# Relational graph layers: on-chip edge sort, gather, aggregation and layer norm

A Trainium2 kernel in raw Bass, and a series of changes to it. Each change is traced through the code, then its result is given.

VectorE builds one-hot rows from the edge lists and TensorE sums them in PSUM, which sorts the edges into tiles of 128 grouped by destination window. For every layer, TensorE transposes `X` window by window into `xt_ps` and multiplies it by the weights, ScalarE copies the results through `xt` and `hout`, and SP stores `hout` into a DRAM table. GpSimd gathers table rows into the 13-slot ring `msg`, TensorE multiplies each tile by a one-hot matrix `emat` (scaled by `weight` after the first layer), and VectorE adds the product to the tile's window of `acc`. VectorE and ScalarE then do layer norm, activation and residual chunk by chunk, while the next layer's products begin. All order between engines comes from hand-written semaphores; in the layers most counts name the last finished window, tile or chunk.

## The inputs

The reference program's inputs, by name, type and shape:

~~~text
x: float32 [3125, 256]
src: int32 [100000]
dst: int32 [100000]
edge_type_4: int32 [100000]
L0_gnn_W: float32 [256, 256]
L1_gnn_weights: float32 [4, 4, 256, 256]
L1_gnn_roots: float32 [4, 256, 256]
L1_gnn_biases: float32 [4, 256]
L1_gnn_ln_gamma: float32 [4, 256]
L1_gnn_ln_beta: float32 [4, 256]
~~~

## The kernel

This version passes the check below.

~~~python
import concourse.bass as bass
from concourse import mybir
from contextlib import ExitStack
def build_program(nc, x, src, dst, etype, w0, weights, roots, biases, gammas, betas, out,
                  h0_table, h_table, inv_dram):
    f32, f16, i32 = mybir.dt.float32, mybir.dt.float16, mybir.dt.int32
    ALU = mybir.AluOpType
    ACT = mybir.ActivationFunctionType
    AXX = mybir.AxisListType.X
    N, D = x.shape
    E = src.shape[0]
    L, R = weights.shape[0], weights.shape[1]
    P = 128
    NW = -(-N // P)
    TAIL = N - (NW - 1) * P
    NPAD = NW * P
    KT = D // P
    EP = 125
    EC = E // EP
    assert EP * EC == E
    NT = (E + NW * (P - 1)) // P
    HALF = 13
    BODY = 2 * HALF
    NG = NT // BODY
    assert NG * BODY == NT
    MT = NT + HALF
    RING = HALF
    NPS = 4
    SR, SU = 4, 8
    HB = NT // 2
    assert HB * 2 == NT and HB <= 512 and EC % SU == 0
    CW = 5
    NC = NW // CW
    CD = CW * D
    EPS = 1e-5
    LOWBITS = 9
    LOW = 1 << LOWBITS
    ctx = ExitStack()
    with ctx:
        def sb(name, shape, dt=f32):
            return ctx.enter_context(nc.sbuf_tensor(name, shape, dt))
        def sem(name):
            return ctx.enter_context(nc.semaphore(name))
        ident = sb("ident", [P, P])
        ones = sb("ones", [P, P])
        before = sb("before", [EP, EP])
        iota = sb("iota", [P, R * P])
        iota16 = sb("iota16", [P, NT], f16)
        zeros16 = sb("zeros16", [P, 512], f16)
        g_src = sb("g_src", [P, NT], i32)
        g_rel = sb("g_rel", [P, NT], i32)
        node = sb("node", [P, MT])
        key = sb("key", [P, NT])
        weight = sb("weight", [P, MT])
        win_f = sb("win_f", [P, NT])
        win_i = sb("win_i", [1, NT], i32)
        dis = sb("dis", [P, NW])
        X = sb("X", [P, NW * D])
        arena = sb("arena", [P, 12800 + 6400])
        X1 = arena[:, 0:NW * D]
        expo = arena[:, 6400:6400 + CD]
        acc = arena[:, 12800:12800 + NW * D]
        inv_b = arena[:, 0:R * NPAD]
        msg = sb("msg", [P, RING, D])
        idx = sb("idx", [P, BODY], i32)
        emat = sb("emat", [P, BODY, P])
        found = sb("found", [P, 2, R, P], f16)
        w0_sb = sb("w0_sb", [P, KT, D])
        w_sb = sb("w_sb", [P, KT, R, D])
        root_sb = sb("root_sb", [P, KT, D])
        bias_sb = sb("bias_sb", [1, D])
        gamma_sb = sb("gamma_sb", [P, D])
        beta_sb = sb("beta_sb", [P, D])
        xt = sb("xt", [P, 2, D])
        hout = sb("hout", [P, CW, R * D])
        stats = sb("stats", [P, NW, 6])
        mean = sb("mean", [P, NW])
        gap = sb("gap", [P, NW])
        sd = sb("sd", [P, NW])
        rstd = sb("rstd", [P, NW])
        nmr = sb("nmr", [P, NW])
        at = [0]
        def tmp(cols, dt=f32):
            a = arena[0:EP, at[0]:at[0] + cols]
            at[0] += cols
            return a if dt is f32 else a.bitcast(dt)
        src_i, dst_i, typ_i = tmp(EC, i32), tmp(EC, i32), tmp(EC, i32)
        t1_i, t2_i = tmp(EC, i32), tmp(EC, i32)
        d_hi, d_lo, val_a, val_b, rel_win = tmp(EC), tmp(EC), tmp(EC), tmp(EC), tmp(EC)
        pos, pos_hi, pos_lo = tmp(EC), tmp(EC), tmp(EC)
        hit, run, one_row = tmp(EC), tmp(EC), tmp(EC)
        tile_hot = tmp(SR * NT // 2, f16).rearrange("p (s n) -> p s n", s=SR)
        slot_a = tmp(SR * P // 2, f16).rearrange("p (s n) -> p s n", s=SR)
        slot_b = tmp(SR * P // 2, f16).rearrange("p (s n) -> p s n", s=SR)
        slot_d = tmp(SR * P // 2, f16).rearrange("p (s n) -> p s n", s=SR)
        rw_hot = tmp(SR * R * NW // 2, f16).rearrange("p (s n) -> p s n", s=SR)
        assert at[0] <= 19200
        a_i = msg[:, 0:4, :].rearrange("p a b -> p (a b)")[:, 0:NT].bitcast(i32)
        b_i = msg[:, 4:8, :].rearrange("p a b -> p (a b)")[:, 0:NT].bitcast(i32)
        c_i = msg[:, 8:12, :].rearrange("p a b -> p (a b)")[:, 0:NT].bitcast(i32)
        tot = sb("tot", [P, NW])
        n_tiles_i = sb("n_tiles_i", [P, NW], i32)
        n_tiles = sb("n_tiles", [P, NW])
        t_end = sb("t_end", [P, NW])
        t_start = sb("t_start", [P, NW])
        run0 = sb("run0", [P, NW])
        cnt = sb("cnt", [P, R * NW])
        inv = sb("inv", [P, R * NW])
        inv_t = sb("inv_t", [R * NW, P])
        deg = sb("deg", [P, NW])
        deg1 = sb("deg1", [P, NW])
        deg_s = sb("deg_s", [P, NW])
        banks = [ctx.enter_context(nc.psum_tensor(f"bank{i}", [P, 512], f32)) for i in range(8)]
        agg_ps = banks[0:NPS]
        xt_ps = banks[0:2]
        root_ps = banks[2:4]
        rel_ps = [banks[4:6], banks[6:8]]
        sa_ps, sb_ps, cnt_ps, misc_ps, inv_ps = banks[0:2], banks[2:4], banks[4], banks[5], banks[6]
        s_edges = sem("s_edges")
        s_x = sem("s_x")
        s_w0 = sem("s_w0")
        s_w = sem("s_w")
        s_gb = sem("s_gb")
        s_const = sem("s_const")
        s_pool = sem("s_pool")
        s_dve = sem("s_dve")
        s_tot = sem("s_tot")
        s_base = sem("s_base")
        s_hot = sem("s_hot")
        s_sort_mm = sem("s_sort_mm")
        s_sorted = sem("s_sorted")
        s_inv = sem("s_inv")
        s_inv_t = sem("s_inv_t")
        s_inv_s = sem("s_inv_s")
        s_inv_w = sem("s_inv_w")
        s_inv_b = sem("s_inv_b")
        s_deg = sem("s_deg")
        s_degs = sem("s_degs")
        s_dis = sem("s_dis")
        s_xpad = sem("s_xpad")
        s_tp = sem("s_tp")
        s_xt = sem("s_xt")
        s_hmm = sem("s_hmm")
        s_hev = sem("s_hev")
        s_hw = [sem(f"s_hw{j}") for j in range(CW)]
        s_idx = sem("s_idx")
        s_msg = [sem(f"s_msg{k}") for k in range(RING)]
        s_em = sem("s_em")
        s_mm = sem("s_mm")
        s_acc = sem("s_acc")
        s_stat = sem("s_stat")
        s_sd = sem("s_sd")
        s_rstd = sem("s_rstd")
        s_norm = sem("s_norm")
        s_min = sem("s_min")
        s_exp = sem("s_exp")
        s_xr = sem("s_xr")
        s_apart = sem("s_apart")
        s_out = sem("s_out")
        MM0 = BODY
        ACC0 = NPS
        block = ctx.enter_context(nc.Block())
        def cols(tensor, start, n):
            return tensor[:, bass.ds(start, n)]
        def apart(eng):
            eng.sem_inc(s_apart, 1)
        @block.sync
        def _(sp):
            for lst, at_ in ((src, src_i), (dst, dst_i), (etype, typ_i)):
                sp.dma_start(at_, lst.rearrange("(p t) -> p t", p=EP)).then_inc(s_edges, 16)
            xv = X[:, :].rearrange("p (w d) -> p w d", w=NW)
            sp.dma_start(xv[:, 0:NW - 1, :],
                         x[0:(NW - 1) * P, :].rearrange("(w p) d -> p w d", p=P)).then_inc(s_x, 16)
            sp.wait_ge(s_xpad, 1)
            sp.dma_start(xv[0:TAIL, NW - 1, :], x[(NW - 1) * P:N, :]).then_inc(s_x, 16)
            sp.dma_start(w0_sb[:, :, :], w0.rearrange("(k p) o -> p k o", p=P)).then_inc(s_w0, 16)
            def load_weights(l):
                for k in range(KT):
                    sp.dma_start(w_sb[:, k, :, :],
                                 weights[bass.ds(l, 1), :, k * P:(k + 1) * P, :]
                                 .rearrange("l r p o -> p (l r) o")).then_inc(s_w, 16)
                sp.dma_start(root_sb[:, :, :],
                             roots[bass.ds(l, 1), :, :].rearrange("l (k p) o -> p (l k) o", p=P)
                             ).then_inc(s_w, 16)
                sp.dma_start(bias_sb[:, :], biases[bass.ds(l, 1), :]).then_inc(s_w, 16)
            def load_affine(l):
                for v, to in ((gammas, gamma_sb), (betas, beta_sb)):
                    sp.dma_start(to[:, :], v[bass.ds(l, 1), :].to_broadcast([P, D])
                                 ).then_inc(s_gb, 16)
            load_weights(0)
            load_affine(0)
            sp.wait_ge(s_inv_s, 1)
            sp.dma_start(inv_dram[:, :], inv_t[:, :]).then_inc(s_inv_w, 16)
            sp.wait_ge(s_inv_w, 16)
            sp.dma_start(inv_b, inv_dram.rearrange("(a r) d -> a (r d)", a=1)
                         .to_broadcast([P, R * NPAD])).then_inc(s_inv_b, 16)
            h0_view = h0_table.rearrange("(w p) o -> w p o", p=P)
            h_view = h_table.rearrange("(r w p) o -> w p r o", r=R, p=P)
            def store_products(hq, first):
                with sp.Fori(0, NC) as c:
                    for j in range(CW):
                        sp.wait_ge(s_hev, hq * NW + c * CW + (j + 1))
                        if first:
                            sp.dma_start(h0_view[bass.ds(c * CW + j, 1), :, :]
                                         .rearrange("w p o -> (w p) o"),
                                         hout[:, j, 0:D]).then_inc(s_hw[j], 16)
                        else:
                            sp.dma_start(h_view[bass.ds(c * CW + j, 1), :, :, :]
                                         .rearrange("w p r o -> (w p) r o"),
                                         hout[:, j, :].rearrange("p (r o) -> p r o", r=R)
                                         ).then_inc(s_hw[j], 16)
            store_products(0, True)
            store_products(1, False)
            with sp.Fori(1, L) as q:
                sp.wait_ge(s_hmm, (q + 1) * NW)
                load_weights(q)
                store_products(q + 1, False)
                sp.wait_ge(s_xr, (q + 1) * NC)
                load_affine(q)
            ov = acc.rearrange("p (w d) -> p w d", w=NW)
            sp.wait_ge(s_norm, (L + 2) * NC)
            sp.dma_start(out[0:(NW - 1) * P, :].rearrange("(w p) d -> p w d", p=P),
                         ov[:, 0:NW - 1, :]).then_inc(s_out, 16)
            sp.dma_start(out[(NW - 1) * P:N, :], ov[0:TAIL, NW - 1, :]).then_inc(s_out, 16)
            sp.wait_ge(s_out, 32)
        @block.gpsimd
        def _(pool):
            pool.memset(X[:, (NW - 1) * D:NW * D], 0.0).then_inc(s_xpad, 1)
            pool.iota(iota[:, :], [[1, R * P]], base=0, channel_multiplier=0,
                      allow_small_or_imprecise_dtypes=True)
            pool.iota(iota16[:, :], [[1, NT]], base=0, channel_multiplier=0,
                      allow_small_or_imprecise_dtypes=True)
            pool.memset(zeros16[:, :], 0.0)
            pool.memset(ones[:, :], 1.0)
            pool.memset(before[:, :], 1.0).then_inc(s_pool, 1)
            pool.memset(ident[:, :], 0.0).then_inc(s_pool, 1)
            pool.wait_ge(s_pool, 1)
            pool.affine_select(out=before[:, :], in_=before[:, :], compare_op=ALU.is_gt, fill=0.0,
                               base=0, pattern=[[1, EP]], channel_multiplier=-1)
            pool.wait_ge(s_pool, 2)
            pool.affine_select(out=ident[:, :], in_=ident[:, :], compare_op=ALU.not_equal,
                               fill=1.0, base=0, pattern=[[-1, P]], channel_multiplier=1
                               ).then_inc(s_const, 1)
            def gather(q, table):
                for j in range(CW):
                    pool.wait_ge(s_hw[j], (q + 1) * (16 * NC))
                apart(pool)
                with pool.Fori(0, NG) as g:
                    for k in range(BODY):
                        if k % HALF == 0:
                            pool.wait_ge(s_idx, q * (2 * NG) + g * 2 + (k // HALF + 1))
                        pool.wait_ge(s_mm, q * NT + g * BODY + (MM0 + k + 1 - RING))
                        apart(pool)
                        pool.indirect_dma_start(
                            out=msg[:, k % RING, :], out_offset=None, in_=table[:, :],
                            in_offset=bass.IndirectOffsetOnAxis(ap=idx[:, k:k + 1], axis=0)
                        ).then_inc(s_msg[k % RING], 16)
            gather(0, h0_table)
            with pool.Fori(1, L) as q:
                gather(q, h_table)
            gather(L, h_table)
        @block.tensor
        def _(pe):
            pe.wait_ge(s_const, 1)
            pe.wait_ge(s_tot, 1)
            pe.matmul(misc_ps[0:EP, 0:NW], before[:, :], tot[0:EP, :], start=True, stop=True
                      ).then_inc(s_mm, MM0)
            pe.matmul(misc_ps[:, 64:64 + NW], ones[0:EP, :], tot[0:EP, :],
                      start=True, stop=True).then_inc(s_base, 1)
            sums = [(sa_ps[0], HB), (sa_ps[1], HB), (sb_ps[0], HB), (sb_ps[1], HB),
                    (cnt_ps, R * NW)]
            for ps, n in sums:
                mm = pe.matmul(ps[:, 0:n], zeros16[0:EP, 0:P], zeros16[0:EP, 0:n],
                               start=True, stop=False)
            mm.then_inc(s_sort_mm, SR)
            with pe.Fori(0, EC // SU) as i:
                for k in range(SU):
                    s = k % SR
                    pe.wait_ge(s_hot, i * SU + (k + 1))
                    for b in range(2):
                        hot = tile_hot[:, s, b * HB:(b + 1) * HB]
                        pe.matmul(sa_ps[b][:, 0:HB], slot_a[:, s, :], hot, start=False, stop=False)
                    for b in range(2):
                        hot = tile_hot[:, s, b * HB:(b + 1) * HB]
                        pe.matmul(sb_ps[b][:, 0:HB], slot_b[:, s, :], hot, start=False, stop=False)
                    pe.matmul(cnt_ps[:, 0:R * NW], slot_d[:, s, :], rw_hot[:, s, :],
                              start=False, stop=False).then_inc(s_sort_mm, 1)
            for ps, n in sums:
                mm = pe.matmul(ps[:, 0:n], zeros16[0:EP, 0:P], zeros16[0:EP, 0:n],
                               start=False, stop=True)
            mm.then_inc(s_sorted, 1)
            pe.wait_ge(s_inv, 1)
            pe.transpose(inv_ps[0:R * NW, 0:P], inv[:, :], ident[:, :]).then_inc(s_inv_t, 1)
            def transpose_window(hq, c, j):
                n = hq * NW + c * CW + j
                pe.wait_ge(s_xt, n if j == 0 else n - 1)
                for k in range(KT):
                    tp = pe.transpose(xt_ps[j % 2][:, k * P:(k + 1) * P],
                                      X[:, c * CD + j * D + k * P:c * CD + j * D + (k + 1) * P],
                                      ident[:, :])
                tp.then_inc(s_tp, 1)
            def multiply_window(hq, c, j, first):
                n = hq * NW + c * CW + j
                pe.wait_ge(s_xt, n + 1)
                pe.wait_ge(s_hev, n if j == 0 else n - 1)
                xk = [xt[:, j % 2, k * P:(k + 1) * P] for k in range(KT)]
                if first:
                    for k in range(KT):
                        mm = pe.matmul(rel_ps[j % 2][0][:, 0:D], xk[k], w0_sb[:, k, :],
                                       start=(k == 0), stop=(k == KT - 1))
                else:
                    for h in range(2):
                        for k in range(KT):
                            pe.matmul(rel_ps[j % 2][h][:, :], xk[k],
                                      w_sb[:, k, 2 * h:2 * h + 2, :].rearrange("p r o -> p (r o)"),
                                      start=(k == 0), stop=(k == KT - 1))
                    for k in range(KT):
                        pe.matmul(root_ps[j % 2][:, 0:D], xk[k], root_sb[:, k, :],
                                  start=(k == 0), stop=False)
                    mm = pe.matmul(root_ps[j % 2][:, 0:D], ones[0:1, :], bias_sb[:, :],
                                   start=False, stop=True)
                mm.then_inc(s_hmm, 1)
            def products(hq, first):
                if first:
                    pe.wait_ge(s_x, 32)
                    pe.wait_ge(s_w0, 16)
                    pe.wait_ge(s_dis, 1)
                else:
                    pe.wait_ge(s_w, hq * (16 * (KT + 2)))
                for c in range(NC):
                    if not first:
                        pe.wait_ge(s_xr, (hq - 1) * NC + c + 1)
                    transpose_window(hq, c, 0)
                    for j in range(CW):
                        if j + 1 < CW:
                            transpose_window(hq, c, j + 1)
                        multiply_window(hq, c, j, first)
            def aggregate(q):
                pe.wait_ge(s_hev, (q + 1) * NW)
                apart(pe)
                with pe.Fori(0, NG) as g:
                    for k in range(BODY):
                        pe.wait_ge(s_em, q * MT + g * BODY + (k + 1))
                        pe.wait_ge(s_msg[k % RING],
                                   (q * (2 * NG) + g * 2 + (k // RING + 1)) * 16)
                        lag = 2 if k < 2 else NPS
                        pe.wait_ge(s_acc, q * NT + g * BODY + (ACC0 + k + 1 - lag))
                        pe.matmul(agg_ps[k % NPS][:, 0:D], emat[:, k, :], msg[:, k % RING, :],
                                  start=True, stop=True).then_inc(s_mm, 1)
            products(0, True)
            aggregate(0)
            products(1, False)
            with pe.Fori(1, L) as q:
                aggregate(q)
                products(q + 1, False)
            aggregate(L)
        @block.scalar
        def _(act):
            act.wait_ge(s_deg, 1)
            act.activation(deg_s[:, :], deg1[:, :], ACT.Sqrt).then_inc(s_degs, 1)
            def copy_transpose(hq, c, j):
                n = hq * NW + c * CW + j
                act.wait_ge(s_tp, n + 1)
                act.wait_ge(s_hmm, n if j == 0 else n - 1)
                act.copy(xt[:, j % 2, :], xt_ps[j % 2][:, 0:D]).then_inc(s_xt, 1)
            def copy_products(hq, c, j, first):
                n = hq * NW + c * CW + j
                act.wait_ge(s_hmm, n + 1)
                act.wait_ge(s_hw[j], (hq * NC + c) * 16)
                if first:
                    act.activation(hout[:, j, 0:D], rel_ps[j % 2][0][:, 0:D], ACT.Identity,
                                   scale=cols(dis, c * CW + j, 1)).then_inc(s_hev, 1)
                else:
                    for h in range(2):
                        act.copy(hout[:, j, h * 2 * D:(h + 1) * 2 * D], rel_ps[j % 2][h][:, :])
                    act.copy(cols(acc, c * CD + j * D, D), root_ps[j % 2][:, 0:D]
                             ).then_inc(s_hev, 1)
            def copy_chunk(hq, c, first=False):
                copy_transpose(hq, c, 0)
                for j in range(CW):
                    if j + 1 < CW:
                        copy_transpose(hq, c, j + 1)
                    copy_products(hq, c, j, first)
            def copy_rows(q, table):
                with act.Fori(0, NG) as g:
                    for h in range(2):
                        act.wait_ge(s_mm, q * NT + g * BODY + (MM0 - HALF + h * HALF))
                        act.copy(idx[:, h * HALF:(h + 1) * HALF],
                                 cols(table, g * BODY + h * HALF, HALF)).then_inc(s_idx, 1)
            def root_of_variance(q):
                act.wait_ge(s_stat, q + 1)
                act.activation(sd[:, :], sd[:, :], ACT.Sqrt).then_inc(s_sd, 1)
                act.wait_ge(s_rstd, q + 1)
            def normalise(c, to):
                for j in range(CW):
                    a = act.activation(cols(to, c * CD + j * D, D), cols(acc, c * CD + j * D, D),
                                       ACT.Identity, bias=cols(nmr, c * CW + j, 1),
                                       scale=cols(rstd, c * CW + j, 1))
                a.then_inc(s_norm, 1)
            def exponentials(q, c):
                act.wait_ge(s_min, (q - 1) * NC + c + 1)
                act.activation(expo, expo, ACT.Exp).then_inc(s_exp, 1)
            act.wait_ge(s_dis, 1)
            with act.Fori(0, NC) as c:
                copy_chunk(0, c, True)
            copy_rows(0, g_src)
            root_of_variance(0)
            normalise(0, X)
            with act.Fori(1, NC) as c:
                normalise(c, X)
                copy_chunk(1, c - 1)
            copy_chunk(1, NC - 1)
            with act.Fori(1, L) as q:
                copy_rows(q, g_rel)
                root_of_variance(q)
                normalise(0, acc)
                normalise(1, acc)
                exponentials(q, 0)
                with act.Fori(2, NC) as c:
                    normalise(c, acc)
                    exponentials(q, c - 1)
                    copy_chunk(q + 1, c - 2)
                exponentials(q, NC - 1)
                copy_chunk(q + 1, NC - 2)
                copy_chunk(q + 1, NC - 1)
            copy_rows(L, g_rel)
            root_of_variance(L)
            normalise(0, acc)
            with act.Fori(1, NC) as c:
                normalise(c, acc)
                exponentials(L, c - 1)
            exponentials(L, NC - 1)
            root_of_variance(L + 1)
            with act.Fori(0, NC) as c:
                normalise(c, acc)
        @block.vector
        def _(dve):
            steps = [0]
            def done(ins, more=0):
                steps[0] += 1
                ins.then_inc(s_dve, 1)
                dve.wait_ge(s_dve, more + steps[0])
            dve.memset(one_row, 1.0)
            dve.wait_ge(s_edges, 48)
            dve.wait_ge(s_const, 1)
            done(dve.tensor_scalar(t1_i, dst_i, 7, None, ALU.arith_shift_right))
            dve.tensor_copy(d_hi, t1_i)
            done(dve.scalar_tensor_tensor(rel_win, typ_i, float(NW), t1_i, ALU.mult, ALU.add))
            done(dve.tensor_scalar(t1_i, dst_i, P - 1, None, ALU.bitwise_and))
            dve.tensor_copy(d_lo, t1_i)
            done(dve.tensor_scalar(t1_i, t1_i, 3, None, ALU.logical_shift_left))
            done(dve.tensor_scalar(t2_i, src_i, LOWBITS, None, ALU.arith_shift_right))
            done(dve.tensor_tensor(t1_i, t1_i, t2_i, ALU.bitwise_or))
            done(dve.tensor_scalar(val_b, t1_i, 1.0, None, ALU.add))
            done(dve.tensor_scalar(t2_i, src_i, LOW - 1, 2, ALU.bitwise_and,
                                   ALU.logical_shift_left))
            done(dve.tensor_tensor(t2_i, t2_i, typ_i, ALU.bitwise_or))
            dve.tensor_copy(val_a, t2_i)
            with dve.Fori(0, NW) as w:
                c = dve.tensor_scalar(hit, d_hi, iota[0:EP, bass.ds(w, 1)], None,
                                      ALU.is_equal, ALU.add, accum_out=tot[0:EP, bass.ds(w, 1)])
                c.then_inc(s_dve, 1)
                dve.wait_ge(s_dve, w + (steps[0] + 1))
            steps[0] += NW
            done(dve.memset(pos, 0.0))
            dve.sem_inc(s_tot, 1)
            dve.wait_ge(s_base, 1)
            done(dve.tensor_scalar(n_tiles_i[:, :], misc_ps[:, 64:64 + NW], float(P - 1), None,
                                   ALU.add))
            done(dve.tensor_scalar(n_tiles_i[:, :], n_tiles_i[:, :], 7, None,
                                   ALU.arith_shift_right))
            done(dve.tensor_copy(n_tiles[:, :], n_tiles_i[:, :]))
            done(dve.tensor_tensor_scan(t_end[:, :], ones[:, 0:NW], n_tiles[:, :], 0.0,
                                        ALU.mult, ALU.add))
            done(dve.tensor_tensor(t_start[:, :], t_end[:, :], n_tiles[:, :], ALU.subtract))
            done(dve.scalar_tensor_tensor(run0[0:EP, :], t_start[0:EP, :], float(P),
                                          misc_ps[0:EP, 0:NW], ALU.mult, ALU.add))
            done(dve.tensor_scalar(run0[0:EP, :], run0[0:EP, :], -1.0, None, ALU.add))
            n0 = steps[0]
            with dve.Fori(0, NW) as w:
                steps[0] = n0
                m = w * 4
                done(dve.tensor_scalar(hit, d_hi, iota[0:EP, bass.ds(w, 1)], None,
                                       ALU.is_equal), m)
                done(dve.tensor_tensor_scan(run, one_row, hit, run0[0:EP, bass.ds(w, 1)],
                                            ALU.mult, ALU.add), m)
                done(dve.tensor_tensor(run, run, hit, ALU.mult), m)
                done(dve.tensor_tensor(pos, pos, run, ALU.add), m)
            steps[0] = n0 + 4 * NW
            done(dve.tensor_copy(t1_i, pos))
            done(dve.tensor_scalar(t2_i, t1_i, 7, None, ALU.arith_shift_right))
            done(dve.tensor_copy(pos_hi, t2_i))
            done(dve.tensor_scalar(t2_i, t1_i, P - 1, None, ALU.bitwise_and))
            done(dve.tensor_copy(pos_lo, t2_i))
            lane = iota[0:EP, 0:P]
            with dve.Fori(0, EC // SU) as i:
                for k in range(SU):
                    s = k % SR
                    t = i * SU + k
                    def at_t(v):
                        return v[:, bass.ds(t, 1)]
                    dve.wait_ge(s_sort_mm, i * SU + (k + 1))
                    dve.tensor_scalar(tile_hot[:, s, :], iota16[0:EP, :], at_t(pos_hi), None,
                                      ALU.is_equal)
                    dve.tensor_scalar(slot_a[:, s, :], lane, at_t(pos_lo), at_t(val_a),
                                      ALU.is_equal, ALU.mult)
                    dve.tensor_scalar(slot_b[:, s, :], lane, at_t(pos_lo), at_t(val_b),
                                      ALU.is_equal, ALU.mult)
                    dve.tensor_scalar(slot_d[:, s, :], lane, at_t(d_lo), None, ALU.is_equal)
                    dve.tensor_scalar(rw_hot[:, s, :], iota16[0:EP, 0:R * NW], at_t(rel_win),
                                      None, ALU.is_equal).then_inc(s_hot, 1)
            dve.wait_ge(s_sorted, 1)
            done(dve.tensor_copy(cnt[:, :], cnt_ps[:, 0:R * NW]))
            done(dve.tensor_scalar(inv[:, :], cnt[:, :], 1.0, None, ALU.max))
            dve.reciprocal(inv[:, :], inv[:, :]).then_inc(s_inv, 1)
            done(dve.tensor_reduce(deg[:, :], cnt[:, :].rearrange("p (r w) -> p w r", r=R),
                                   AXX, ALU.add))
            dve.tensor_scalar(deg1[:, :], deg[:, :], 1.0, None, ALU.max).then_inc(s_deg, 1)
            for b in range(2):
                half = slice(b * HB, (b + 1) * HB)
                dve.tensor_copy(a_i[:, half], sa_ps[b][:, 0:HB])
                dve.tensor_scalar(b_i[:, half], sb_ps[b][:, 0:HB], -1.0, None, ALU.add)
                done(dve.tensor_scalar(c_i[:, half], sb_ps[b][:, 0:HB], -1.0, 0.0, ALU.add,
                                       ALU.max))
            done(dve.tensor_scalar(b_i, b_i, 3, None, ALU.arith_shift_right))
            done(dve.memset(node[:, NT:MT], -1.0))
            done(dve.memset(weight[:, NT:MT], 0.0))
            done(dve.tensor_copy(node[:, 0:NT], b_i))
            done(dve.tensor_scalar(c_i, c_i, 7, LOWBITS, ALU.bitwise_and,
                                   ALU.logical_shift_left))
            done(dve.tensor_scalar(b_i, a_i, 2, None, ALU.arith_shift_right))
            done(dve.tensor_tensor(g_src[:, :], b_i, c_i, ALU.bitwise_or))
            done(dve.tensor_scalar(a_i, a_i, 3, None, ALU.bitwise_and))
            dve.scalar_tensor_tensor(g_rel[:, :], a_i, float(NPAD), g_src[:, :],
                                     ALU.mult, ALU.add)
            done(dve.scalar_tensor_tensor(key[:, :], a_i, float(P), node[:, 0:NT],
                                          ALU.mult, ALU.add))
            dve.wait_ge(s_inv_t, 1)
            dve.tensor_copy(inv_t[:, :], inv_ps[0:R * NW, 0:P]).then_inc(s_inv_s, 1)
            dve.wait_ge(s_degs, 1)
            done(dve.reciprocal(deg_s[:, :], deg_s[:, :]))
            dve.scalar_tensor_tensor(dis[:, :], deg[:, :], 0.0, deg_s[:, :],
                                     ALU.is_gt, ALU.mult).then_inc(s_dis, 1)
            done(dve.memset(win_f[:, :], -1.0))
            with dve.Fori(0, NW) as w:
                dve.scalar_tensor_tensor(win_f[:, :], iota16[:, :], t_start[:, bass.ds(w, 1)],
                                         win_f[:, :], ALU.is_ge, ALU.add).then_inc(s_dve, 1)
                dve.wait_ge(s_dve, w + (steps[0] + 1))
            steps[0] += NW
            done(dve.tensor_copy(win_i[:, :], win_f[0:1, :]))
            dve.memset(acc, 0.0).then_inc(s_acc, ACC0)
            def edge_matrix(q, t, k, first, free):
                if free is not None:
                    dve.wait_ge(s_mm, free)
                dve.tensor_scalar(emat[:, k % BODY, :], iota[:, 0:P],
                                  node[:, bass.ds(t, 1)],
                                  None if first else weight[:, bass.ds(t, 1)],
                                  ALU.is_equal, ALU.bypass if first else ALU.mult
                                  ).then_inc(s_em, 1)
            inv_v = inv_b.rearrange("p (r w d) -> p r w d", r=R, w=NW)
            key_v = iota[:, :].rearrange("p (r d) -> p r d", r=R)
            def messages(q, first):
                for k in range(HALF):
                    edge_matrix(q, k, k, first, None)
                if first:
                    dve.wait_ge(s_inv_b, 16)
                with dve.Fori(0, NG) as g:
                    for h in range(2):
                        _, wins = nc.values_load_multi_w_load_instructions(
                            win_i[0:1, bass.ds(g * BODY + h * HALF, HALF)],
                            engines=[mybir.EngineType.DVE],
                            min_val=0, max_val=NW - 1,
                            skip_runtime_bounds_check_because="a tile's window is counted over NW windows")
                        for i in range(HALF):
                            k = h * HALF + i
                            t = g * BODY + k
                            edge_matrix(q, t + HALF, k + HALF, first,
                                        q * NT + g * BODY + (MM0 + k + HALF + 1 - BODY))
                            if first:
                                dve.scalar_tensor_tensor(
                                    found[:, k % 2, :, :], key_v, key[:, bass.ds(t, 1)],
                                    inv_v[:, :, bass.ds(wins[i], 1), :]
                                    .rearrange("p r w d -> p r (w d)"),
                                    ALU.is_equal, ALU.mult, accum_out=weight[:, bass.ds(t, 1)])
                            dve.wait_ge(s_mm, q * NT + g * BODY + (MM0 + k + 1))
                            dve.wait_ge(s_acc, q * NT + g * BODY + (ACC0 + k))
                            a = cols(acc, wins[i] * D, D)
                            dve.tensor_tensor(a, a, agg_ps[k % NPS][:, 0:D], ALU.add
                                              ).then_inc(s_acc, 1)
            def statistics(w, more):
                done(dve.bn_stats(stats[:, bass.ds(w, 1), :].rearrange("p w s -> p (w s)"),
                                  cols(acc, w * D, D)), more)
            def scales(q, more):
                mean_e, dev_e, mean_o, dev_o = (stats[:, :, k] for k in (1, 2, 4, 5))
                done(dve.tensor_tensor(mean[:, :], mean_e, mean_o, ALU.add), more)
                done(dve.tensor_scalar(mean[:, :], mean[:, :], 0.5, None, ALU.mult), more)
                done(dve.tensor_tensor(gap[:, :], mean_e, mean_o, ALU.subtract), more)
                done(dve.scalar_tensor_tensor(gap[:, :], gap[:, :], 0.25, gap[:, :],
                                              ALU.mult, ALU.mult), more)
                done(dve.tensor_tensor(sd[:, :], dev_e, dev_o, ALU.add), more)
                done(dve.scalar_tensor_tensor(sd[:, :], sd[:, :], 1.0 / D, gap[:, :],
                                              ALU.mult, ALU.add), more)
                dve.tensor_scalar(sd[:, :], sd[:, :], EPS, None, ALU.add).then_inc(s_stat, 1)
                dve.wait_ge(s_sd, q + 1)
                done(dve.reciprocal(rstd[:, :], sd[:, :]), more)
                dve.scalar_tensor_tensor(nmr[:, :], mean[:, :], -1.0, rstd[:, :],
                                         ALU.mult, ALU.mult).then_inc(s_rstd, 1)
            messages(0, True)
            dve.wait_ge(s_acc, ACC0 + NT)
            n0 = steps[0]
            with dve.Fori(0, NW) as w:
                steps[0] = n0
                done(dve.scalar_tensor_tensor(cols(acc, w * D, D), cols(acc, w * D, D),
                                              cols(dis, w, 1), cols(X, w * D, D),
                                              ALU.mult, ALU.add), w * 2)
                statistics(w, w * 2)
            steps[0] = n0 + 2 * NW
            scales(0, 0)
            with dve.Fori(0, NC) as c:
                dve.wait_ge(s_norm, c + 1)
                dve.tensor_copy(cols(X1, c * CD, CD), cols(X, c * CD, CD)).then_inc(s_xr, 1)
            def relational(q, more):
                messages(q, False)
                dve.wait_ge(s_acc, q * NT + (ACC0 + NT))
                apart(dve)
                n = steps[0]
                with dve.Fori(0, NW) as w:
                    steps[0] = n
                    statistics(w, w + more)
                steps[0] = n + NW
                scales(q, more)
                dve.wait_ge(s_gb, q * 32)
                apart(dve)
                n = steps[0]
                with dve.Fori(0, NC) as c:
                    steps[0] = n
                    m = c * 3 + more
                    y = cols(acc, c * CD, CD)
                    y3 = y.rearrange("p (w d) -> p w d", w=CW)
                    xc = cols(X, c * CD, CD)
                    dve.wait_ge(s_norm, q * NC + c + 1)
                    for v, op in ((gamma_sb, ALU.mult), (beta_sb, ALU.add)):
                        done(dve.tensor_tensor(y3, y3, v[:, :].rearrange("p (w d) -> p w d", w=1)
                                               .to_broadcast([P, CW, D]), op), m)
                    dve.tensor_scalar(expo, y, 0.0, None, ALU.min).then_inc(s_min, 1)
                    dve.wait_ge(s_exp, (q - 1) * NC + c + 1)
                    done(dve.scalar_tensor_tensor(y, y, 0.0, expo, ALU.max, ALU.add), m)
                    dve.scalar_tensor_tensor(xc, y, -1.0, xc, ALU.add, ALU.add
                                             ).then_inc(s_xr, 1)
                steps[0] = n + 3 * NC
            n0 = steps[0]
            per_layer = NW + 7 + 3 * NC
            with dve.Fori(1, L) as q:
                steps[0] = n0
                relational(q, (q - 1) * per_layer)
                assert steps[0] == n0 + per_layer
            steps[0] = n0 + (L - 1) * per_layer
            relational(L, 0)
            dve.wait_ge(s_xr, (L + 1) * NC)
            n0 = steps[0]
            with dve.Fori(0, NW) as w:
                steps[0] = n0
                done(dve.tensor_tensor(cols(acc, w * D, D), cols(X, w * D, D), cols(X1, w * D, D),
                                       ALU.add), w * 2)
                statistics(w, w * 2)
            steps[0] = n0 + 2 * NW
            scales(L + 1, 0)
_INS = ['x', 'src', 'dst', 'edge_type_4', 'L0_gnn_W', 'L1_gnn_weights', 'L1_gnn_roots',
        'L1_gnn_biases', 'L1_gnn_ln_gamma', 'L1_gnn_ln_beta']
def kernel(**inputs):
    import numpy as _np
    import concourse.bacc as _bacc
    from concourse.bass_utils import run_bass_kernel_spmd as _run
    f32 = mybir.dt.float32
    nc = _bacc.Bacc("TRN2", target_bir_lowering=False, num_devices=1)
    arrays, args = {}, []
    for name in _INS:
        a = _np.ascontiguousarray(inputs[name])
        arrays[f"in_{name}_dram"] = a
        args.append(nc.dram_tensor(f"in_{name}_dram", a.shape, mybir.dt.from_np(a.dtype),
                                   kind="ExternalInput").ap())
    n, d = inputs['x'].shape
    r = inputs['L1_gnn_weights'].shape[1]
    rows = -(-n // 128) * 128
    out = nc.dram_tensor("out_0_dram", (n, d), f32, kind="ExternalOutput").ap()
    h0_table = nc.dram_tensor("h0_table", (rows, d), f32, kind="Internal").ap()
    h_table = nc.dram_tensor("h_table", (r * rows, d), f32, kind="Internal").ap()
    inv_dram = nc.dram_tensor("inv_dram", (r * rows // 128, 128), f32, kind="Internal").ap()
    build_program(nc, *args, out, h0_table, h_table, inv_dram)
    res = _run(nc, [arrays], core_ids=[0])
    return res.results[0]["out_0_dram"]
~~~

## The check

Each version is built for the chip and then run in the instruction-level simulator with its race detector on. The run must end, and the outputs must be finite and agree with the reference within bounds. A version can fail by a data race (a PSUM bank conflict among them), a semaphore race, a deadlock, NaN or inf, wrong values, a read of memory that it has not written, or a refusal by the build. The simulator fills memory that was never written with NaN and refuses most reads of bytes that still belong to an earlier tile.

## Change 1, to the kernel above

~~~diff
--- before.py
+++ after.py
@@ -155,7 +155,6 @@
         s_min = sem("s_min")
         s_exp = sem("s_exp")
         s_xr = sem("s_xr")
-        s_apart = sem("s_apart")
         s_out = sem("s_out")
         MM0 = BODY
         ACC0 = NPS
@@ -163,7 +162,7 @@
         def cols(tensor, start, n):
             return tensor[:, bass.ds(start, n)]
         def apart(eng):
-            eng.sem_inc(s_apart, 1)
+            eng.wait_ge(s_const, 1)
         @block.sync
         def _(sp):
             for lst, at_ in ((src, src_i), (dst, dst_i), (etype, typ_i)):
~~~

The change removes the semaphore s_apart and makes apart wait for s_const to reach 1 where it used to increment s_apart. Two things are to be checked: whether a wait on s_const in gather, aggregate and relational separates the neighbouring waits and instructions as the increment did, and whether s_const reaches 1 without depending on any engine that waits for it in apart.

`apart` is called twice in `gather`, once in `aggregate` and twice in `relational`. `s_apart` occurs in its declaration and in `eng.sem_inc(s_apart, 1)`, so the increment carried no order to another engine. The order comes from the waits around it: `pool.wait_ge(s_mm, ...)` still precedes `pool.indirect_dma_start(`, and the Trainium skill's DMA page says that the issuing sequencer makes such a wait before it dispatches the DMA. One wait behind another is already usual here: `gather` has five on `s_hw[j]` in a row, and the matmul in `aggregate` stands behind three. The new wait adds a condition and removes none.

`s_const` gets its increment from the second `pool.affine_select`, which needs `s_pool` at 2. Both increments of `s_pool` come from Pool's own earlier memsets of `before` and `ident`. Pool enters `gather` after these lines, PE opens with `pe.wait_ge(s_const, 1)`, and DVE passes the same wait right after `s_edges`. The count therefore depends on Pool's preamble alone, and every wait in `apart` is met.

Verdict: it passes the check.

Result: the version passed the check.

## Change 2, on top of change 1

~~~diff
--- before.py
+++ after.py
@@ -64,7 +64,7 @@
         msg = sb("msg", [P, RING, D])
         idx = sb("idx", [P, BODY], i32)
         emat = sb("emat", [P, BODY, P])
-        found = sb("found", [P, 2, R, P], f16)
+        found = sb("found", [P, R, P])
         w0_sb = sb("w0_sb", [P, KT, D])
         w_sb = sb("w_sb", [P, KT, R, D])
         root_sb = sb("root_sb", [P, KT, D])
@@ -577,7 +577,7 @@
                                         q * NT + g * BODY + (MM0 + k + HALF + 1 - BODY))
                             if first:
                                 dve.scalar_tensor_tensor(
-                                    found[:, k % 2, :, :], key_v, key[:, bass.ds(t, 1)],
+                                    found[:, :, :], key_v, key[:, bass.ds(t, 1)],
                                     inv_v[:, :, bass.ds(wins[i], 1), :]
                                     .rearrange("p r w d -> p r (w d)"),
                                     ALU.is_equal, ALU.mult, accum_out=weight[:, bass.ds(t, 1)])
~~~

The change turns found from two alternating f16 halves into one f32 buffer of the same byte size, which every tile of the first messages pass writes. Two things are to be checked: whether each write of found is known to be complete before the next tile's write of it starts, and whether the f32 output leaves the accum_out sums in weight correct.

In `messages(0, True)` DVE issues, for tile t, `edge_matrix` for tile t + 13, the `scalar_tensor_tensor` into `found`, and the add into `acc`. The first increments `s_em`, the last `s_acc`. Between the `found` writes of tiles 0 and 1 stand three waits. The add of tile 0 waits for `s_mm` at MM0 + 1 = 27, which proves matmul 0 and, through `s_em` at 1, edge matrix 0. It also waits for `s_acc` at 4, supplied by the memset of `acc`. Edge matrix 14 waits for `s_mm` at 15, already passed.

Every DVE instruction proved by these waits was issued before tile 0's write of `found`. The Trainium skill's VectorE page says that the DRAIN is no data-visibility fence, so tile 1's write to the same bytes is a write-write race.

At the second place, at most one of the R·P products per partition is nonzero, f32 keeps it exactly, and each tile sums into its own column of `weight`. Nothing reads `found`, so no value depends on which write lands last; the check's race rule is broken all the same.

Verdict: it fails with a data race.

Result: the version failed with a data race.

~~~text
RaceCondition: Single-core race (core 0)
WRITE(found) without proper synchronization with prior op WRITE(found) which is DVE instruction #4218, but this WRITE is only synchronized with DVE instructions through #4204.
Prior Instruction I-4038 : DVE TensorScalarPtr out=[dt.float32@found_set:[[512, 128], [1, 512]], dt.float32@weight_set:R[DVE_tmp_4036][[819, 128], [1, 1]]] in=[dt.float32@iota_set:[[512, 128], [1, 512]], dt.float32@key_set:R[DVE_tmp_4039][[806, 128], [1, 1]], dt.float32@arena_set:R[DVE_tmp_4045][[19200, 128], [3200, 4], [1, 128]]] op0=AluOpType.is_equal reverse0=False op1=AluOpType.mult reverse1=False apply_transpose=False is_tensor_scalar_addr=False is_scalar_tensor_tensor=True is_tensor_tensor_scan=False negate_second_output=False 
[cut]
~~~

## Change 3, to the kernel above

~~~diff
--- before.py
+++ after.py
@@ -159,6 +159,7 @@
         s_out = sem("s_out")
         MM0 = BODY
         ACC0 = NPS
+        BUF = 2
         block = ctx.enter_context(nc.Block())
         def cols(tensor, start, n):
             return tensor[:, bass.ds(start, n)]
@@ -199,7 +200,7 @@
             def store_products(hq, first):
                 with sp.Fori(0, NC) as c:
                     for j in range(CW):
-                        sp.wait_ge(s_hev, hq * NW + c * CW + (j + 1))
+                        sp.wait_ge(s_hev, hq * NW + c * CW + (BUF + j + 1))
                         if first:
                             sp.dma_start(h0_view[bass.ds(c * CW + j, 1), :, :]
                                          .rearrange("w p o -> (w p) o"),
@@ -212,7 +213,7 @@
             store_products(0, True)
             store_products(1, False)
             with sp.Fori(1, L) as q:
-                sp.wait_ge(s_hmm, (q + 1) * NW)
+                sp.wait_ge(s_hmm, q * NW + (BUF + NW))
                 load_weights(q)
                 store_products(q + 1, False)
                 sp.wait_ge(s_xr, (q + 1) * NC)
@@ -273,6 +274,7 @@
                 mm = pe.matmul(ps[:, 0:n], zeros16[0:EP, 0:P], zeros16[0:EP, 0:n],
                                start=True, stop=False)
             mm.then_inc(s_sort_mm, SR)
+            pe.sem_inc(s_hmm, BUF)
             with pe.Fori(0, EC // SU) as i:
                 for k in range(SU):
                     s = k % SR
@@ -293,7 +295,7 @@
             pe.transpose(inv_ps[0:R * NW, 0:P], inv[:, :], ident[:, :]).then_inc(s_inv_t, 1)
             def transpose_window(hq, c, j):
                 n = hq * NW + c * CW + j
-                pe.wait_ge(s_xt, n if j == 0 else n - 1)
+                pe.wait_ge(s_xt, n + (BUF if j == 0 else BUF - 1))
                 for k in range(KT):
                     tp = pe.transpose(xt_ps[j % 2][:, k * P:(k + 1) * P],
                                       X[:, c * CD + j * D + k * P:c * CD + j * D + (k + 1) * P],
@@ -301,8 +303,8 @@
                 tp.then_inc(s_tp, 1)
             def multiply_window(hq, c, j, first):
                 n = hq * NW + c * CW + j
-                pe.wait_ge(s_xt, n + 1)
-                pe.wait_ge(s_hev, n if j == 0 else n - 1)
+                pe.wait_ge(s_xt, n + (BUF + 1))
+                pe.wait_ge(s_hev, n + (BUF if j == 0 else BUF - 1))
                 xk = [xt[:, j % 2, k * P:(k + 1) * P] for k in range(KT)]
                 if first:
                     for k in range(KT):
@@ -336,7 +338,7 @@
                             transpose_window(hq, c, j + 1)
                         multiply_window(hq, c, j, first)
             def aggregate(q):
-                pe.wait_ge(s_hev, (q + 1) * NW)
+                pe.wait_ge(s_hev, q * NW + (BUF + NW))
                 apart(pe)
                 with pe.Fori(0, NG) as g:
                     for k in range(BODY):
@@ -356,17 +358,20 @@
             aggregate(L)
         @block.scalar
         def _(act):
+            act.sem_inc(s_xt, BUF)
+            act.sem_inc(s_hev, BUF)
             act.wait_ge(s_deg, 1)
             act.activation(deg_s[:, :], deg1[:, :], ACT.Sqrt).then_inc(s_degs, 1)
             def copy_transpose(hq, c, j):
                 n = hq * NW + c * CW + j
                 act.wait_ge(s_tp, n + 1)
-                act.wait_ge(s_hmm, n if j == 0 else n - 1)
+                act.wait_ge(s_hmm, n + (BUF if j == 0 else BUF - 1))
                 act.copy(xt[:, j % 2, :], xt_ps[j % 2][:, 0:D]).then_inc(s_xt, 1)
-            def copy_products(hq, c, j, first):
+            def copy_products(hq, c, j, first, stored):
                 n = hq * NW + c * CW + j
-                act.wait_ge(s_hmm, n + 1)
-                act.wait_ge(s_hw[j], (hq * NC + c) * 16)
+                act.wait_ge(s_hmm, n + (BUF + 1))
+                if stored:
+                    act.wait_ge(s_hw[j], (hq * NC + c) * 16)
                 if first:
                     act.activation(hout[:, j, 0:D], rel_ps[j % 2][0][:, 0:D], ACT.Identity,
                                    scale=cols(dis, c * CW + j, 1)).then_inc(s_hev, 1)
@@ -375,12 +380,12 @@
                         act.copy(hout[:, j, h * 2 * D:(h + 1) * 2 * D], rel_ps[j % 2][h][:, :])
                     act.copy(cols(acc, c * CD + j * D, D), root_ps[j % 2][:, 0:D]
                              ).then_inc(s_hev, 1)
-            def copy_chunk(hq, c, first=False):
+            def copy_chunk(hq, c, first=False, stored=True):
                 copy_transpose(hq, c, 0)
                 for j in range(CW):
                     if j + 1 < CW:
                         copy_transpose(hq, c, j + 1)
-                    copy_products(hq, c, j, first)
+                    copy_products(hq, c, j, first, stored)
             def copy_rows(q, table):
                 with act.Fori(0, NG) as g:
                     for h in range(2):
@@ -401,7 +406,8 @@
                 act.wait_ge(s_min, (q - 1) * NC + c + 1)
                 act.activation(expo, expo, ACT.Exp).then_inc(s_exp, 1)
             act.wait_ge(s_dis, 1)
-            with act.Fori(0, NC) as c:
+            copy_chunk(0, 0, True, stored=False)
+            with act.Fori(1, NC) as c:
                 copy_chunk(0, c, True)
             copy_rows(0, g_src)
             root_of_variance(0)
~~~

The change starts s_hmm, s_hev and s_xt at BUF through sem_inc, adds BUF to their waits, and peels the first copy_chunk without its s_hw wait. Two things are to be checked: whether every wait on s_hmm, s_hev and s_xt still names the same completed window as before, and whether the peeled chunk writes only hout slots that no earlier store reads.

`act.sem_inc(s_xt, BUF)` and `act.sem_inc(s_hev, BUF)` open the scalar block, and `pe.sem_inc(s_hmm, BUF)` stands before PE's sort loop, ahead of the first transpose. Each counter then reads 2 plus the windows finished. The waits on `s_hmm` (`copy_transpose`, `copy_products`, SP's layer loop), on `s_hev` (`store_products`, `multiply_window`, `aggregate`) and on `s_xt` (`transpose_window`, `multiply_window`) all rise by 2. Each names the same finished window. A wait met before its `sem_inc` is only stricter, and the `sem_inc` lines stand ahead of the window loops that need them, so no circle arises.

In the peeled chunk hq and c are 0, where the dropped wait asked `s_hw[j]` for (0 · NC + 0) · 16 = 0. The five `copy_products` calls write slots 0 to 4 of `hout` once each. SP stores slot j of that chunk after `s_hev` reaches 2 + j + 1, which window j's copy supplies. So each slot's first store follows its first write, and at c = 1 the kept wait asks for 16, that store's full completion.

Verdict: it passes the check.

Result: the version passed the check.

## Change 4, on top of change 3

~~~diff
--- before.py
+++ after.py
@@ -200,7 +200,7 @@
             def store_products(hq, first):
                 with sp.Fori(0, NC) as c:
                     for j in range(CW):
-                        sp.wait_ge(s_hev, hq * NW + c * CW + (BUF + j + 1))
+                        sp.wait_ge(s_hev, hq * NW + c * CW + (j + 1))
                         if first:
                             sp.dma_start(h0_view[bass.ds(c * CW + j, 1), :, :]
                                          .rearrange("w p o -> (w p) o"),
~~~

The change drops BUF from the s_hev wait in store_products, while s_hev still receives its initial increment of BUF from the scalar engine. Two things are to be checked: whether the s_hev value awaited proves that copy_products has written hout[:, j] for the window being stored, and whether the s_hw[j] counts still mean that h0_table and h_table hold finished rows when gather reads them.

`act.sem_inc(s_hev, BUF)` at the top of the scalar block sets `s_hev` to 2 before any window is copied. For hq, c and j equal to 0, `store_products` now waits for `s_hev` at 1, which this increment alone satisfies. SP's last waits before it, on `s_inv_s` and `s_inv_w`, concern `inv_t` and `inv_dram`. The DMA therefore may read `hout[:, 0, 0:D]` with window 0 not copied.

ACT writes that slot in the peeled chunk behind `s_hmm` at n + 3 = 3, and with `stored=False` it makes no wait on `s_hw[0]`. Neither the DMA's read nor ACT's write is ordered before the other: a data race on `hout`. In general the store of window n needs n + 1 − 2 = n − 1 copies, which proves windows up to n − 2.

At the second place, `s_hw[j]` still gains 16 per finished store, so `gather` still learns that DMAs have landed. The rows may be bytes ACT had not written, NaN in the simulator. The race is met at ACT's first write of `hout`.

Verdict: it fails with a data race.

Result: the version failed with a data race.

~~~text
RaceCondition: Single-core race (core 0)
WRITE(hout) without proper synchronization with prior op READ(hout) that updates s_hw0 to 16, but this WRITE only waited on s_hw0 >= 0. The prior op is SDMA packets on HWDGE queue of SP (qSPDynamicHW) engines 0,1,2,3,4,5,6,7,8,9,10,11,12,13,14,15 (#14 on engine 0).
Prior Instruction I-83 :  SP DMACopy out=[dt.float32@h0_table_set:R[SP_tmp_81][[256, 128], [1, 256]], R64[SP_bcreg1_lo:SP_bcreg1_hi]] in=[dt.float32@hout_set:[[5120, 128], [1, 256]], R64[SP_bcreg1_lo:SP_bcreg1_hi]] queue=qSPDynamicHW mode=Copy oob_is_err=True cce_op=AluOpType.bypass single_packet=False ant_dge_precooked=True  update:S[s_hw0]+=16
[cut]
~~~

## Change 5, on top of change 3

~~~diff
--- before.py
+++ after.py
@@ -295,7 +295,7 @@
             pe.transpose(inv_ps[0:R * NW, 0:P], inv[:, :], ident[:, :]).then_inc(s_inv_t, 1)
             def transpose_window(hq, c, j):
                 n = hq * NW + c * CW + j
-                pe.wait_ge(s_xt, n + (BUF if j == 0 else BUF - 1))
+                pe.wait_ge(s_xt, n if j == 0 else n - 1)
                 for k in range(KT):
                     tp = pe.transpose(xt_ps[j % 2][:, k * P:(k + 1) * P],
                                       X[:, c * CD + j * D + k * P:c * CD + j * D + (k + 1) * P],
~~~

The change drops BUF from the s_xt wait in transpose_window, while s_xt still starts at BUF and multiply_window keeps its shifted waits. Two things are to be checked: whether the waits PE has passed before each transpose prove that copy_transpose has emptied the xt_ps bank being overwritten, and whether the same holds at j == 0, where the previous chunk's last window used the same bank.

Within a chunk PE issues transposes T and multiplies M as T0, T1, M0, T2, M1, T3, M2, T4, M3, M4. Transpose Tj writes `xt_ps[j % 2]`, so for j of 2 or more it overwrites the bank of T(j − 2). M(j − 2) stands before Tj, and its wait is `s_xt` at (n − 2) + 3 = n + 1 for Tj's window n. With the start value of 2, that means n − 1 copies, so `copy_transpose` of window n − 2 has emptied the bank. The weakened wait in Tj itself proves less, but the TensorE page of the Trainium skill says that MATMULs start in program order, and a transpose is one. Tj cannot pass M(j − 2).

At j == 0, T0 overwrites bank 0, last written by T4 of the previous chunk. M4 of that chunk precedes T0 and waited for window 4's copy. T1 overwrites bank 1, last written by T3, and M3 had waited for its copy. After `aggregate`, which uses the same banks, the wait on `s_xr` in `products` still stands before each chunk's transposes.

Verdict: it passes the check.

Result: the version passed the check.

## Change 6, on top of change 5

~~~diff
--- before.py
+++ after.py
@@ -303,8 +303,8 @@
                 tp.then_inc(s_tp, 1)
             def multiply_window(hq, c, j, first):
                 n = hq * NW + c * CW + j
-                pe.wait_ge(s_xt, n + (BUF + 1))
-                pe.wait_ge(s_hev, n + (BUF if j == 0 else BUF - 1))
+                pe.wait_ge(s_xt, n + 1)
+                pe.wait_ge(s_hev, n if j == 0 else n - 1)
                 xk = [xt[:, j % 2, k * P:(k + 1) * P] for k in range(KT)]
                 if first:
                     for k in range(KT):
~~~

The change drops BUF from both waits in multiply_window, on s_xt and on s_hev, while both semaphores still start at BUF. Two things are to be checked: whether the s_xt wait proves that copy_transpose has written xt[:, j % 2] for the window being multiplied, and whether the s_hev wait proves that copy_products has emptied the rel_ps and root_ps banks about to be overwritten.

`s_xt` holds 2 from `act.sem_inc(s_xt, BUF)` before any copy. For window 0, `multiply_window` now waits for `s_xt` at 1, so it may read `xt[:, 0]` before ACT has written it. The same wait was also what held back the transposes behind it. Window 2's `transpose_window` asks for n − 1 = 1, and PE issues it straight after the multiply of window 0.

At the second place, window 2's multiply waits for `s_hev` at 1, while `s_hev` starts at 2. `rel_ps[0]` may still hold window 0's product, so that wait proves nothing either.

PE thus runs the transposes of windows 0 and 1, the multiply of window 0 and the transpose of window 2 with zero copies made. The last writes `xt_ps[0]`, from which ACT still has to copy window 0. ACT's copy waits for `s_tp` at 1 and `s_hmm` at 2, which window 0's transpose and `pe.sem_inc(s_hmm, BUF)` supply. Its read of bank 0 and PE's write are unordered, a PSUM bank conflict. This copy reads its bank before it writes `xt`, so the bank conflict precedes the `xt` race.

Verdict: it fails with a data race.

Result: the version failed with a data race.

~~~text
PsumBankConflict: PSUM bank conflict (core 0): Activation READ(bank0) and the earlier PE WRITE(bank0) both use PSUM bank 0, partitions 0-31, and nothing orders them: the earlier instruction is PE instruction #4021 and engine Activation is only synchronized with PE instructions through #4015. Two engines may not access one 2048-byte PSUM bank within the same 32-partition quadrant at the same time, reads included and whether or not their bytes overlap (here partitions 0-127 on PE and 0-127 on Activation): the bank is one single-ported RAM per partition and the hardware does not arbitrate. On trn2 the NEFF runs to completion and NRT reports TRAINIUM_NC_ERROR_TYPE_PSUM_COLLISION (NRT_EXEC_COMPLETED_WITH_ERR, code 1004), a colliding read can return corrupted data and a colliding Activation or DVE write is mostly dropped; measured for every pairing of a PE write, an Activation read or write and a DVE read or write in one block, clean across quadrants and across banks. Order the two with a semaphore wait, or put them on different banks. (neuron-cc's scheduler fences such pairs, in a pass concourse does not run; Tile serializes the accesses to each PSUM bank.)
[cut]
~~~
